# A change to a kernel

A Trainium2 kernel in Tile. Each change is traced through the code before it is run; then its result is given, and at the end why.

## The inputs

From the reference program:

~~~python
kernel_name = 'mk_xattn_ffn_d1_seqx_r2_b63e39'
~~~

The reference program's inputs, by name, type and shape:

~~~text
x: float32 [8, 1024, 1024]
ctx_2048: float32 [8, 64, 1024]
mask_BxS2_bk0: bool [8, 64]
L0_ffn_factors: float32 [8, 1024, 1024]
L0_ffn_bias: float32 [1024]
~~~

## The kernel

This version passes the check below.

~~~python
import math
from contextlib import ExitStack
import concourse.bass as bass
import concourse.tile as tile
from concourse import mybir
from concourse.bass import ts
from concourse.masks import make_identity
from concourse._compat import with_exitstack
F32 = mybir.dt.float32
AF = mybir.ActivationFunctionType
ALU = mybir.AluOpType
AX = mybir.AxisListType
EPS = 1e-5
NEG = 1e30
@with_exitstack
def kernel_body(
    ctx: ExitStack,
    tc: tile.TileContext,
    x: bass.AP,
    mem: bass.AP,
    mask: bass.AP,
    factors: bass.AP,
    bias: bass.AP,
    out: bass.AP,
):
    nc = tc.nc
    P = 128
    B, S, D = x.shape
    M = mem.shape[1]
    R = factors.shape[0]
    Q = 32
    NA = P // Q
    DA = D // NA
    NC = DA // Q
    KH = NC // 2
    H = D // 2
    G = 4 * P
    NG = B * S // G
    GPB = S // G
    ISR = 1.0 / math.sqrt(R)
    xf = x.flatten_outer_dims()
    of = out.flatten_outer_dims()
    ctx.enter_context(tc.manual_schedule())
    const = ctx.enter_context(tc.tile_pool(name="const", bufs=1))
    xpool = ctx.enter_context(tc.tile_pool(name="xpool", bufs=12))
    big = ctx.enter_context(tc.tile_pool(name="big", bufs=9))
    work = ctx.enter_context(tc.tile_pool(name="work", bufs=1))
    small = ctx.enter_context(tc.tile_pool(name="small", bufs=3))
    psum = ctx.enter_context(tc.tile_pool(name="psum", bufs=4, space=bass.MemoryType.PSUM))
    spare = []
    def bank(name: str, tag: str = "ps"):
        if tag == "ps" and spare:
            spare.append(spare.pop(0))
            tag = spare[0]
        return psum.tile([P, 512], F32, tag=tag, name=name, bufs=4 if tag == "ps" else 2)
    def big_tile(shape, name: str):
        return big.tile(shape, F32, tag="big", name=name)
    ident = const.tile([P, P], F32, name="ident")
    make_identity(nc, ident)
    neghalf = const.tile([P, 4], F32, name="neghalf")
    nc.gpsimd.memset(neghalf, -0.5)
    mask_raw = const.tile([P, B, M], mask.dtype, name="mask_raw")
    maskf = const.tile([P, B, M], F32, name="maskf")
    valid = const.tile([P, B], F32, name="valid")
    bias_bc = const.tile([P, D], F32, name="bias_bc")
    st = {}
    def load_memory(b: int, eng):
        m = work.tile([P, D], F32, tag="mem", name=f"mem_{b}")
        eng.dma_start(m[:M], mem[b])
        eng.dma_start(m[M:], mem[b])
        st["mem", b] = m
    def centre_memory(b: int, eng):
        m = st["mem", b]
        mc = xpool.tile([P, D], F32, tag="x", name=f"memc_{b}")
        msum = small.tile([P, 1], F32, tag="msum", name=f"msum_{b}")
        nc.scalar.activation(mc[:M], m[:M], AF.Copy, accum_out=msum[:M])
        mneg = small.tile([P, 1], F32, tag="mneg", name=f"mneg_{b}")
        nc.gpsimd.tensor_scalar_mul(mneg[:M], msum[:M], -1.0 / D)
        nc.scalar.activation(mc[:M], m[:M], AF.Identity, bias=mneg[:M])
        mb = work.tile([P, M // Q, DA], F32, tag="memb", name=f"memb_{b}")
        for a in range(NA):
            for g in range(M // Q):
                eng.dma_start(mb[ts(a, Q), g, :], mc[ts(g, Q), ts(a, DA)])
        st["memb", b] = mb
    def transpose_memory(b: int):
        mT = work.tile([P, NC, M], F32, tag="memT", name=f"memT_{b}")
        mb = st.pop(("memb", b)).rearrange("p g (i c) -> p g c i", i=Q)
        nc.vector.transpose(mT.rearrange("p c (g j) -> p g c j", j=Q), mb)
        st["memT", b] = mT
    def load_blocks(g: int, eng):
        for h in range(2):
            xb = big_tile([P, 8, DA], f"xb_{g}_{h}")
            t0 = g * G + h * 2 * P
            for a in range(NA):
                eng.dma_start(
                    xb[ts(a, Q)],
                    xf[t0 : t0 + 2 * P, ts(a, DA)].rearrange("(t j) d -> j t d", j=Q),
                )
            st["xb", g, h] = xb
    def load_rows(g: int, eng):
        for t in range(4):
            xt = xpool.tile([P, D], F32, tag="x", name=f"x_{g}_{t}")
            eng.dma_start(xt, xf[ts(4 * g + t, P), :])
            st["x", g, t] = xt
    def row_sums(g: int):
        s1 = small.tile([P, 4], F32, tag="s1", name=f"sum_{g}")
        junk = work.tile([P, D], F32, tag="junk", name=f"junk_{g}")
        for t in range(4):
            nc.scalar.activation(junk, st["x", g, t], AF.Copy, accum_out=s1[:, t : t + 1])
        nmean = small.tile([P, 4], F32, tag="nmean", name=f"nmean_{g}")
        nc.gpsimd.tensor_scalar_mul(nmean, s1, -1.0 / D)
        st["nmean", g] = nmean
    def row_squares(g: int):
        nmean = st.pop(("nmean", g))
        ss = small.tile([P, 4], F32, tag="ss", name=f"ss_{g}")
        junk = work.tile([P, D], F32, tag="junk", name=f"junk2_{g}")
        for t in range(4):
            nc.scalar.activation(
                junk, st["x", g, t], AF.Square, bias=nmean[:, t : t + 1], accum_out=ss[:, t : t + 1]
            )
        rs = small.tile([P, 4], F32, tag="rs", name=f"rs_{g}")
        nc.gpsimd.tensor_scalar_add(rs, ss, D * EPS)
        nc.gpsimd.tensor_tensor(rs, rs, neghalf, ALU.pow)
        st["rs", g] = rs
    def transpose_blocks(g: int, h: int):
        xb = st["xb", g, h]
        xT = big_tile([P, NC, 8 * Q], f"xT_{g}_{h}")
        nc.vector.transpose(
            xT.rearrange("p c (t j) -> p t c j", j=Q), xb.rearrange("p t (i c) -> p t c i", i=Q)
        )
        st["xb", g, h] = xT
    def scores(g: int):
        mT = st["memT", g // GPB]
        ps = bank(f"scT_{g}")
        for c in range(NC):
            for h in range(2):
                nc.tensor.matmul(
                    ps[ts(h, M), : 2 * P],
                    mT[:, c, :],
                    st["xb", g, h][:, c, :],
                    start=(c == 0),
                    stop=(c == NC - 1),
                )
        scT = work.tile([P, 2 * P], F32, tag="scT", name=f"scTs_{g}")
        nc.scalar.copy(scT, ps[:, : 2 * P])
        st.pop(("xb", g, 0)), st.pop(("xb", g, 1))
        st["scT", g] = scT
    def scores_back(g: int):
        scT = st.pop(("scT", g))
        ps = bank(f"sc_{g}")
        for q in range(2):
            nc.tensor.transpose(ps[:, ts(q, P)], scT[:, ts(q, P)], ident)
        st["sc", g] = ps
    def softmax(g: int):
        b = g // GPB
        sc = st.pop(("sc", g))[:, : 2 * P].rearrange("p (q h m) -> p q h m", q=2, h=2)
        rs = st.pop(("rs", g)).rearrange("p (h q) -> p q h", h=2)
        s = work.tile([P, 2, 2, M], F32, tag="sm", name=f"sm_{g}")
        nc.vector.tensor_tensor(
            s, sc, rs.unsqueeze(3).broadcast_to([P, 2, 2, M]), ALU.mult
        )
        s4 = s.rearrange("p q h m -> p (q h) m")
        nc.vector.tensor_tensor(
            s4, s4, maskf[:, b, :].unsqueeze(1).broadcast_to([P, 4, M]), ALU.add
        )
        nmax = small.tile([P, 4], F32, tag="nmax", name=f"nmax_{g}")
        nc.vector.tensor_reduce(nmax, s4, AX.X, ALU.max, negate=True)
        e = work.tile([P, 4, M], F32, tag="e", name=f"e_{g}")
        den = small.tile([P, 4], F32, tag="den", name=f"den_{g}")
        for k in range(4):
            nc.scalar.activation(
                e[:, k], s4[:, k], AF.Exp, bias=nmax[:, k : k + 1], accum_out=den[:, k : k + 1]
            )
        st["e", g], st["den", g] = e, den
    def weights_back(g: int):
        b = g // GPB
        e = st.pop(("e", g)).rearrange("p k m -> p (k m)")
        rden = small.tile([P, 4], F32, tag="rden", name=f"rden_{g}")
        nc.vector.reciprocal(rden, st.pop(("den", g)))
        st["rden", g] = rden
        ps = bank(f"eTp_{g}")
        for q in range(2):
            nc.tensor.transpose(ps[:, ts(q, P)], e[:, ts(q, P)], ident)
        eT = work.tile([P, 2, P], F32, tag="eT", name=f"eT_{g}")
        nc.scalar.mul(eT.rearrange("p q t -> p (q t)"), ps[:, : 2 * P], valid[:, b : b + 1])
        st["eT", g] = eT
    def read_out(g: int, q: int):
        m = st["mem", g // GPB]
        eT = st["eT", g]
        for n in range(2):
            for h in range(2):
                ps = bank(f"ro_{g}_{q}_{n}_{h}")
                nc.tensor.matmul(
                    ps, eT[ts(h, M), q, :], m[ts(h, M), ts(n, H)], start=True, stop=True
                )
                st["ro", g, q, n, h] = ps
    def residual(g: int, q: int):
        rden = st["rden", g]
        for n in range(2):
            for h in range(2):
                xt = st["x", g, 2 * h + q][:, ts(n, H)]
                k = 2 * q + h
                nc.vector.scalar_tensor_tensor(
                    xt, st.pop(("ro", g, q, n, h)), rden[:, k : k + 1], xt, ALU.mult, ALU.add
                )
    def norm_stats(g: int, q: int):
        mv = small.tile([P, 2, 2], F32, tag="mv", name=f"mv_{g}_{q}")
        for h in range(2):
            xt = st["x", g, 2 * h + q]
            stats = small.tile([P, 2, 6], F32, tag="stats", name=f"st_{g}_{q}_{h}")
            for n in range(2):
                nc.vector.bn_stats(stats[:, n, :], xt[:, ts(n, H)])
            nc.vector.bn_aggr(mv[:, h, :], stats)
        rstd = small.tile([P, 2], F32, tag="rstd", name=f"rstd_{g}_{q}")
        nc.gpsimd.tensor_scalar_add(rstd, mv[:, :, 1], EPS)
        nc.gpsimd.tensor_tensor(rstd, rstd, neghalf[:, :2], ALU.pow)
        nb = small.tile([P, 2], F32, tag="nb", name=f"nb_{g}_{q}")
        nc.gpsimd.tensor_tensor(nb, mv[:, :, 0], rstd, ALU.mult)
        nc.gpsimd.tensor_scalar_mul(nb, nb, -1.0)
        st["norm", g, q] = rstd, nb
    def normalize(g: int, q: int):
        rstd, nb = st.pop(("norm", g, q))
        h2 = big_tile([P, 2, D], f"h_{g}_{q}")
        for h in range(2):
            nc.scalar.activation(
                h2[:, h, :],
                st["x", g, 2 * h + q],
                AF.Identity,
                bias=nb[:, h : h + 1],
                scale=rstd[:, h : h + 1],
            )
        st["h", g, q] = h2
    def add_bias(g: int, q: int):
        for h in range(2):
            xt = st["x", g, 2 * h + q]
            nc.gpsimd.tensor_add(xt, xt, bias_bc)
    def relayout(g: int, q: int, eng):
        h2 = st.pop(("h", g, q))
        hb = big_tile([P, 2, 4, DA], f"hb_{g}_{q}")
        for t in range(4):
            for a in range(NA):
                eng.dma_start(hb[ts(a, Q), :, t, :], h2[ts(t, Q), :, ts(a, DA)])
        st["hb", g, q] = hb
    def transpose_rows(g: int, q: int):
        hb = st.pop(("hb", g, q))
        hT = big_tile([P, 2, NC, P], f"hT_{g}_{q}")
        for h in range(2):
            nc.vector.transpose(
                hT[:, h].rearrange("p c (t j) -> p t c j", j=Q),
                hb[:, h].rearrange("p t (i c) -> p t c i", i=Q),
            )
        st["hT", g, q] = hT
    def combine_rows(g: int, q: int, which=(1, 2, 4, 3)):
        hT = st["hT", g, q]
        a11, a12 = hT[:, 0, :KH], hT[:, 0, KH:]
        a21, a22 = hT[:, 1, :KH], hT[:, 1, KH:]
        if which[0] == 1:
            s1, s2, s4 = (
                work.tile([P, KH, P], F32, tag=f"s_{k}", name=f"s{k}_{g}_{q}") for k in (1, 2, 4)
            )
            st["ops", g, q] = {
                1: (a11, "b11"),
                5: (s1, "t1"),
                6: (s2, "t2"),
                3: (s4, "b22"),
                7: (a21, "t3"),
                2: (a12, "b21"),
                4: (a22, "t4"),
            }
            st["s", g, q] = s1, s2, s4
        s1, s2, s4 = st["s", g, q]
        for k in which:
            if k == 1:
                nc.vector.tensor_add(s1, a21, a22)
            if k == 2:
                nc.vector.tensor_sub(s2, s1, a11)
            if k == 4:
                nc.vector.tensor_sub(s4, a12, s2)
            if k == 3:
                nc.vector.tensor_sub(a21, a11, a21)
    wq = {}
    UNITS = [(1, "u", True), (5, "v", True), (6, "u", False), (3, "v", False),
             (7, "u", False), (2, "z", True), (4, "u", False)]
    GIVES = {1: (0, 0), 5: (1, 1), 6: (0, 1), 3: (0, 1), 7: (1, 1), 2: (0, 0), 4: (1, 0)}
    def product(g: int, q: int, u: int):
        p, key, first = UNITS[u]
        lhs, rhs = st["ops", g, q][p]
        if first:
            st["y", g, q, key] = bank(f"y{key}_{g}_{q}", "ps" if key == "z" else key)
        ps = st["y", g, q, key]
        for c in range(KH):
            nc.tensor.matmul(
                ps,
                lhs[:, c, :],
                wq[rhs][:, c, :],
                start=(first and c == 0),
                stop=(c == KH - 1),
                skip_group_check=True,
            )
    def give(g: int, q: int, u: int):
        p, key, _ = UNITS[u]
        h, n = GIVES[p]
        xt = st["x", g, 2 * h + q][:, ts(n, H)]
        nc.vector.scalar_tensor_tensor(xt, st["y", g, q, key], ISR, xt, ALU.mult, ALU.add)
    def store(g: int, q: int, eng):
        for h in range(2):
            t = 2 * h + q
            eng.dma_start(of[ts(4 * g + t, P), :], st.pop(("x", g, t)))
    for key in ("b11", "t2", "b22", "b21", "t1", "t3", "t4"):
        wq[key] = const.tile([P, KH, H], F32, name=key)
    QUADS = [("b11", "t2"), ("b21", "b22")]
    NS = NC // 2
    def load_factor(step: int, r: int):
        f = big_tile([P, 2, D], f"f_{step}_{r}")
        nc.sync.dma_start(
            f, factors[r].rearrange("(p c) e -> p c e", c=NC)[:, 2 * step : 2 * step + 2, :]
        )
        return f
    def sum_on_pe(f, first: bool, last: bool, banks):
        for c in range(2):
            for n in range(2):
                nc.tensor.matmul(banks[c, n], ident, f[:, c, ts(n, H)], start=first, stop=last)
    def combine_factors(step: int):
        c = slice(2 * (step % 2), 2 * (step % 2) + 2)
        w = {key: tile[:, c, :] for key, tile in wq.items()}
        if step < 2:
            nc.vector.tensor_sub(w["t1"], w["t2"], w["b11"])
        else:
            nc.vector.tensor_sub(w["t3"], w["b22"], wq["t2"][:, c, :])
            nc.vector.tensor_sub(w["t2"], w["b22"], w["t1"])
            nc.vector.tensor_sub(w["t4"], w["b21"], w["t2"])
    nc.scalar.dma_start(
        mask_raw.rearrange("p b m -> p (b m)"),
        mask.rearrange("b m -> (b m)").partition_broadcast(P),
    )
    load_memory(0, nc.scalar)
    load_blocks(0, nc.sync)
    load_rows(0, nc.scalar)
    nc.scalar.dma_start(bias_bc, bias.partition_broadcast(P))
    nc.vector.tensor_copy(maskf, mask_raw)
    nc.vector.tensor_reduce(valid, maskf, AX.X, ALU.max)
    nc.vector.tensor_scalar(maskf, maskf, NEG, -NEG, ALU.mult, ALU.add)
    done = set()
    def unit(g: int, q: int, u: int):
        product(g, q, u)
        give(g, q, u)
        done.add((g, q, u))
    def beside(i: int, s: int):
        if (i, s) == (0, 0):
            centre_memory(0, nc.scalar)
            row_sums(0)
            transpose_blocks(0, 0)
            transpose_blocks(0, 1)
        if (i, s) == (0, 1):
            transpose_memory(0)
            row_squares(0)
        if (i, s) == (0, 2):
            scores(0)
        if (i, s) == (0, 3):
            scores_back(0)
            softmax(0)
        if (i, s) == (1, 0):
            weights_back(0)
            read_out(0, 0)
            residual(0, 0)
        if (i, s) == (1, 1):
            norm_stats(0, 0)
            read_out(0, 1)
            normalize(0, 0)
            relayout(0, 0, nc.sync)
            residual(0, 1)
        if (i, s) == (1, 2):
            norm_stats(0, 1)
            normalize(0, 1)
            add_bias(0, 0)
            relayout(0, 1, nc.scalar)
        if (i, s) == (1, 3):
            transpose_rows(0, 0)
            add_bias(0, 1)
        if (i, s) == (2, 0):
            combine_rows(0, 0)
            unit(0, 0, 0)
            transpose_rows(0, 1)
        if (i, s) == (2, 1):
            unit(0, 0, 1)
        if (i, s) == (2, 2):
            combine_rows(0, 1, (1,))
            unit(0, 1, 0)
            load_blocks(1, nc.sync)
        if (i, s) == (2, 3):
            unit(0, 1, 1)
            load_rows(1, nc.scalar)
        if (i, s) == (3, 1):
            transpose_blocks(1, 0)
            row_sums(1)
        if (i, s) == (3, 2):
            transpose_blocks(1, 1)
            row_squares(1)
    for step in range(NS):
        left, right = (wq[key][:, 2 * (step % 2) : 2 * (step % 2) + 2, :] for key in QUADS[step // 2])
        sums = {(c, n): bank(f"sum_{step}_{c}_{n}") for c in range(2) for n in range(2)}
        first = None
        for s in range(4):
            f = load_factor(step, s)
            fp = load_factor(step, 4 + s)
            sum_on_pe(fp, s == 0, s == 3, sums)
            if s == 0:
                first = f
            else:
                for n, w in enumerate((left, right)):
                    nc.vector.tensor_add(w, (first if s == 1 else f)[:, :, ts(n, H)], f[:, :, ts(n, H)] if s == 1 else w)
            spare[:] = ["u", "v"]
            beside(step, s)
            spare.clear()
        for n, w in enumerate((left, right)):
            for c in range(2):
                nc.vector.tensor_add(w[:, c, :], sums[c, n], w[:, c, :])
        combine_factors(step)
    for g in range(NG):
        n, m = g + 1, g + 2
        more, most = n < NG, m < NG
        bn = n // GPB
        if g > 0:
            store(g - 1, 1, nc.sync)
        if most:
            load_blocks(m, nc.sync)
            load_rows(m, nc.sync)
        for k in range(14):
            q, u = divmod(k, 7)
            if (g, q, u) not in done:
                product(g, q, u)
            if k == 0:
                if g > 0:
                    combine_rows(g, 0, (4, 3))
                if more:
                    scores(n)
            if k == 1:
                if g > 0:
                    transpose_rows(g, 1)
                if more:
                    scores_back(n)
            if k == 2 and more:
                softmax(n)
            if k == 3:
                if more:
                    weights_back(n)
                if g > 0:
                    combine_rows(g, 1, (1, 2))
            if k == 4:
                if more:
                    read_out(n, 0)
                if most:
                    row_sums(m)
                combine_rows(g, 1, (4, 3) if g > 0 else (2, 4, 3))
                if g > 0:
                    add_bias(g, 1)
            if k == 5 and more:
                residual(n, 0)
            if k == 6 and more:
                norm_stats(n, 0)
                read_out(n, 1)
            if k == 7:
                store(g, 0, nc.sync)
                if more:
                    normalize(n, 0)
                    relayout(n, 0, nc.sync)
                    residual(n, 1)
                if m % GPB == 0 and most:
                    load_memory(m // GPB, nc.sync)
            if k == 8 and more:
                norm_stats(n, 1)
                add_bias(n, 0)
                normalize(n, 1)
                relayout(n, 1, nc.sync)
            if k == 9 and most:
                transpose_blocks(m, 0)
                row_squares(m)
                if m % GPB == 0:
                    centre_memory(m // GPB, nc.sync)
            if k == 10 and most:
                transpose_blocks(m, 1)
            if k == 12 and more:
                transpose_rows(n, 0)
            if k == 13:
                if more:
                    combine_rows(n, 0, (1, 2))
                if most and m % GPB == 0:
                    transpose_memory(m // GPB)
            if (g, q, u) not in done:
                give(g, q, u)
    store(NG - 1, 1, nc.sync)
_INS = ["x", "ctx_2048", "mask_BxS2_bk0", "L0_ffn_factors", "L0_ffn_bias"]
_OUTS = [((8, 1024, 1024), "float32")]
def kernel(**inputs):
    import numpy as _np
    import concourse.bacc as _bacc
    import concourse.tile as _tile
    from concourse import mybir as _mybir
    from concourse.bass_utils import run_bass_kernel_spmd as _run
    nc = _bacc.Bacc("TRN2", target_bir_lowering=False, num_devices=1)
    arrays, args = {}, []
    for name in _INS:
        a = _np.ascontiguousarray(inputs[name])
        arrays[f"in_{name}_dram"] = a
        args.append(nc.dram_tensor(f"in_{name}_dram", a.shape, _mybir.dt.from_np(a.dtype), kind="ExternalInput").ap())
    for i, (shape, dtype) in enumerate(_OUTS):
        dt = _mybir.dt.from_np(_np.dtype(dtype))
        args.append(nc.dram_tensor(f"out_{i}_dram", shape, dt, kind="ExternalOutput").ap())
    with _tile.TileContext(nc) as tc:
        kernel_body(tc, *args)
    r = _run(nc, [arrays], core_ids=[0])
    got = tuple(r.results[0][f"out_{i}_dram"] for i in range(len(_OUTS)))
    return got[0]
~~~

## The check

Each version is built for the chip and then run in the instruction-level simulator with its race detector on. The run must end, and the outputs must be finite and agree with the reference within bounds. A version can fail by a data race, a semaphore race, a deadlock, NaN or inf, wrong values, a read of memory that it has not written, or a refusal by the build. The simulator fills memory that was never written with NaN and refuses most reads of bytes that still belong to an earlier tile. Tile gives a tile its slot at its first write; tiles of one tag take their slots in the order in which the code first writes them, while other ready work may be reordered; a deadlock over slots is found when the kernel is built.

## Change 1, to the kernel above

~~~diff
--- before.py
+++ after.py
@@ -46,13 +46,14 @@
     big = ctx.enter_context(tc.tile_pool(name="big", bufs=9))
     work = ctx.enter_context(tc.tile_pool(name="work", bufs=1))
     small = ctx.enter_context(tc.tile_pool(name="small", bufs=3))
-    psum = ctx.enter_context(tc.tile_pool(name="psum", bufs=4, space=bass.MemoryType.PSUM))
-    spare = []
-    def bank(name: str, tag: str = "ps"):
-        if tag == "ps" and spare:
-            spare.append(spare.pop(0))
-            tag = spare[0]
-        return psum.tile([P, 512], F32, tag=tag, name=name, bufs=4 if tag == "ps" else 2)
+    psum = ctx.enter_context(tc.tile_pool(name="psum", bufs=1, space=bass.MemoryType.PSUM))
+    COMMON = ["ps0", "ps1", "ps2", "ps3"]
+    ring = list(COMMON)
+    def bank(name: str, tag: str = ""):
+        if not tag:
+            ring.append(ring.pop(0))
+            tag = ring[-1]
+        return psum.tile([P, 512], F32, tag=tag, name=name)
     def big_tile(shape, name: str):
         return big.tile(shape, F32, tag="big", name=name)
     ident = const.tile([P, P], F32, name="ident")
@@ -69,7 +70,7 @@
         eng.dma_start(m[:M], mem[b])
         eng.dma_start(m[M:], mem[b])
         st["mem", b] = m
-    def centre_memory(b: int, eng):
+    def centre_memory(b: int):
         m = st["mem", b]
         mc = xpool.tile([P, D], F32, tag="x", name=f"memc_{b}")
         msum = small.tile([P, 1], F32, tag="msum", name=f"msum_{b}")
@@ -77,15 +78,14 @@
         mneg = small.tile([P, 1], F32, tag="mneg", name=f"mneg_{b}")
         nc.gpsimd.tensor_scalar_mul(mneg[:M], msum[:M], -1.0 / D)
         nc.scalar.activation(mc[:M], m[:M], AF.Identity, bias=mneg[:M])
-        mb = work.tile([P, M // Q, DA], F32, tag="memb", name=f"memb_{b}")
-        for a in range(NA):
-            for g in range(M // Q):
-                eng.dma_start(mb[ts(a, Q), g, :], mc[ts(g, Q), ts(a, DA)])
-        st["memb", b] = mb
+        st["memc", b] = mc
     def transpose_memory(b: int):
+        mc = st.pop(("memc", b))
+        ps = bank(f"memTp_{b}")
+        for c in range(NC):
+            nc.tensor.transpose(ps[:, ts(c, M)], mc[:M, c::NC], ident[:M, :M])
         mT = work.tile([P, NC, M], F32, tag="memT", name=f"memT_{b}")
-        mb = st.pop(("memb", b)).rearrange("p g (i c) -> p g c i", i=Q)
-        nc.vector.transpose(mT.rearrange("p c (g j) -> p g c j", j=Q), mb)
+        nc.scalar.copy(mT.rearrange("p c m -> p (c m)"), ps)
         st["memT", b] = mT
     def load_blocks(g: int, eng):
         for h in range(2):
@@ -129,6 +129,26 @@
             xT.rearrange("p c (t j) -> p t c j", j=Q), xb.rearrange("p t (i c) -> p t c i", i=Q)
         )
         st["xb", g, h] = xT
+    def transpose_rows_pe(src, n: int, banks_of: int, put):
+        for c0 in range(0, NC, banks_of):
+            ps = bank("tp")
+            for c in range(banks_of):
+                for t in range(n):
+                    nc.tensor.transpose(ps[:, ts(c * n + t, P)], src[t][:, c0 + c :: NC], ident)
+            nc.scalar.copy(put(c0), ps)
+    def transpose_x_pe(g: int, h: int):
+        xT = big_tile([P, NC, 2 * P], f"xT_{g}_{h}")
+        flat = xT.rearrange("p c t -> p (c t)")
+        rows = [st["x", g, 2 * h + t] for t in range(2)]
+        transpose_rows_pe(rows, 2, 2, lambda c0: flat[:, c0 * 2 * P : (c0 + 2) * 2 * P])
+        st["xb", g, h] = xT
+    def transpose_h_pe(g: int, q: int):
+        h2 = st.pop(("h", g, q))
+        hT = big_tile([P, 2, NC, P], f"hT_{g}_{q}")
+        for h in range(2):
+            flat = hT[:, h].rearrange("p c t -> p (c t)")
+            transpose_rows_pe([h2[:, h]], 1, 4, lambda c0: flat[:, c0 * P : (c0 + 4) * P])
+        st["hT", g, q] = hT
     def scores(g: int):
         mT = st["memT", g // GPB]
         ps = bank(f"scT_{g}")
@@ -218,13 +238,17 @@
         nc.gpsimd.tensor_tensor(nb, mv[:, :, 0], rstd, ALU.mult)
         nc.gpsimd.tensor_scalar_mul(nb, nb, -1.0)
         st["norm", g, q] = rstd, nb
-    def normalize(g: int, q: int):
+    def normalize(g: int, q: int, chunks: bool = True):
         rstd, nb = st.pop(("norm", g, q))
         h2 = big_tile([P, 2, D], f"h_{g}_{q}")
         for h in range(2):
+            src, dst = st["x", g, 2 * h + q], h2[:, h, :]
+            if chunks:
+                src = src.rearrange("p (a i c) -> p a c i", a=NA, c=NC)
+                dst = dst.rearrange("p (a c i) -> p a c i", a=NA, c=NC)
             nc.scalar.activation(
-                h2[:, h, :],
-                st["x", g, 2 * h + q],
+                dst,
+                src,
                 AF.Identity,
                 bias=nb[:, h : h + 1],
                 scale=rstd[:, h : h + 1],
@@ -247,7 +271,7 @@
         for h in range(2):
             nc.vector.transpose(
                 hT[:, h].rearrange("p c (t j) -> p t c j", j=Q),
-                hb[:, h].rearrange("p t (i c) -> p t c i", i=Q),
+                hb[:, h].rearrange("p t (c i) -> p t c i", i=Q),
             )
         st["hT", g, q] = hT
     def combine_rows(g: int, q: int, which=(1, 2, 4, 3)):
@@ -286,7 +310,7 @@
         p, key, first = UNITS[u]
         lhs, rhs = st["ops", g, q][p]
         if first:
-            st["y", g, q, key] = bank(f"y{key}_{g}_{q}", "ps" if key == "z" else key)
+            st["y", g, q, key] = bank(f"y{key}_{g}_{q}", "" if key == "z" else f"{key}{q}")
         ps = st["y", g, q, key]
         for c in range(KH):
             nc.tensor.matmul(
@@ -334,9 +358,7 @@
         mask.rearrange("b m -> (b m)").partition_broadcast(P),
     )
     load_memory(0, nc.scalar)
-    load_blocks(0, nc.sync)
-    load_rows(0, nc.scalar)
-    nc.scalar.dma_start(bias_bc, bias.partition_broadcast(P))
+    load_rows(0, nc.sync)
     nc.vector.tensor_copy(maskf, mask_raw)
     nc.vector.tensor_reduce(valid, maskf, AX.X, ALU.max)
     nc.vector.tensor_scalar(maskf, maskf, NEG, -NEG, ALU.mult, ALU.add)
@@ -346,80 +368,97 @@
         give(g, q, u)
         done.add((g, q, u))
     def beside(i: int, s: int):
+        if (i, s) == (0, -1):
+            centre_memory(0)
+            transpose_memory(0)
+            transpose_x_pe(0, 0)
+            transpose_x_pe(0, 1)
+            scores(0)
+            row_sums(0)
+            row_squares(0)
         if (i, s) == (0, 0):
-            centre_memory(0, nc.scalar)
-            row_sums(0)
-            transpose_blocks(0, 0)
-            transpose_blocks(0, 1)
+            scores_back(0)
         if (i, s) == (0, 1):
-            transpose_memory(0)
-            row_squares(0)
+            softmax(0)
+            nc.scalar.dma_start(bias_bc, bias.partition_broadcast(P))
         if (i, s) == (0, 2):
-            scores(0)
-        if (i, s) == (0, 3):
-            scores_back(0)
-            softmax(0)
-        if (i, s) == (1, 0):
             weights_back(0)
             read_out(0, 0)
             residual(0, 0)
-        if (i, s) == (1, 1):
+        if (i, s) == (0, 3):
             norm_stats(0, 0)
             read_out(0, 1)
-            normalize(0, 0)
-            relayout(0, 0, nc.sync)
             residual(0, 1)
+        if (i, s) == (1, 0):
+            normalize(0, 0, False)
+            norm_stats(0, 1)
+            transpose_h_pe(0, 0)
+        if (i, s) == (1, 1):
+            add_bias(0, 0)
+            normalize(0, 1, False)
+            transpose_h_pe(0, 1)
         if (i, s) == (1, 2):
-            norm_stats(0, 1)
-            normalize(0, 1)
-            add_bias(0, 0)
-            relayout(0, 1, nc.scalar)
+            combine_rows(0, 0)
+            load_rows(1, nc.sync)
         if (i, s) == (1, 3):
-            transpose_rows(0, 0)
             add_bias(0, 1)
+            combine_rows(0, 1, (1,))
         if (i, s) == (2, 0):
-            combine_rows(0, 0)
             unit(0, 0, 0)
-            transpose_rows(0, 1)
+            unit(0, 0, 1)
         if (i, s) == (2, 1):
-            unit(0, 0, 1)
+            transpose_x_pe(1, 0)
         if (i, s) == (2, 2):
-            combine_rows(0, 1, (1,))
+            transpose_x_pe(1, 1)
+            row_sums(1)
+        if (i, s) == (2, 3):
+            scores(1)
+            row_squares(1)
+        if (i, s) == (3, 0):
+            scores_back(1)
+            softmax(1)
+        if (i, s) == (3, 1):
+            weights_back(1)
+            read_out(1, 0)
+            residual(1, 0)
+        if (i, s) == (3, 2):
+            norm_stats(1, 0)
+            read_out(1, 1)
+            normalize(1, 0)
+            relayout(1, 0, nc.scalar)
+            residual(1, 1)
+        if (i, s) == (3, 3):
+            norm_stats(1, 1)
+            normalize(1, 1)
+            relayout(1, 1, nc.scalar)
             unit(0, 1, 0)
-            load_blocks(1, nc.sync)
-        if (i, s) == (2, 3):
             unit(0, 1, 1)
-            load_rows(1, nc.scalar)
-        if (i, s) == (3, 1):
-            transpose_blocks(1, 0)
-            row_sums(1)
-        if (i, s) == (3, 2):
-            transpose_blocks(1, 1)
-            row_squares(1)
     for step in range(NS):
-        left, right = (wq[key][:, 2 * (step % 2) : 2 * (step % 2) + 2, :] for key in QUADS[step // 2])
-        sums = {(c, n): bank(f"sum_{step}_{c}_{n}") for c in range(2) for n in range(2)}
-        first = None
+        c2 = slice(2 * (step % 2), 2 * (step % 2) + 2)
+        w2 = [wq[key][:, c2, :] for key in QUADS[step // 2]]
+        sums = {(c, n): bank(f"sum_{step}_{c}_{n}", COMMON[2 * c + n]) for c in range(2) for n in range(2)}
+        ring[:] = ["u0", "v0", "u1", "v1"] if step < 2 else ["u1", "v1"]
+        beside(step, -1)
+        before = None
         for s in range(4):
             f = load_factor(step, s)
             fp = load_factor(step, 4 + s)
             sum_on_pe(fp, s == 0, s == 3, sums)
-            if s == 0:
-                first = f
-            else:
-                for n, w in enumerate((left, right)):
-                    nc.vector.tensor_add(w, (first if s == 1 else f)[:, :, ts(n, H)], f[:, :, ts(n, H)] if s == 1 else w)
-            spare[:] = ["u", "v"]
+            if s > 0:
+                for n, w in enumerate(w2):
+                    nc.vector.tensor_add(w, w if before is None else before[:, :, ts(n, H)], f[:, :, ts(n, H)])
+            before = f if s == 0 else None
             beside(step, s)
-            spare.clear()
-        for n, w in enumerate((left, right)):
+        for n, w in enumerate(w2):
             for c in range(2):
                 nc.vector.tensor_add(w[:, c, :], sums[c, n], w[:, c, :])
         combine_factors(step)
+    ring[:] = COMMON
     for g in range(NG):
         n, m = g + 1, g + 2
         more, most = n < NG, m < NG
-        bn = n // GPB
+        attend = more and n > 1
+        fresh = most and m % GPB == 0
         if g > 0:
             store(g - 1, 1, nc.sync)
         if most:
@@ -432,60 +471,61 @@
             if k == 0:
                 if g > 0:
                     combine_rows(g, 0, (4, 3))
-                if more:
+                if attend:
                     scores(n)
             if k == 1:
                 if g > 0:
                     transpose_rows(g, 1)
-                if more:
+                if attend:
                     scores_back(n)
-            if k == 2 and more:
+            if k == 2 and attend:
                 softmax(n)
             if k == 3:
-                if more:
+                if attend:
                     weights_back(n)
                 if g > 0:
                     combine_rows(g, 1, (1, 2))
             if k == 4:
-                if more:
+                if attend:
                     read_out(n, 0)
                 if most:
                     row_sums(m)
                 combine_rows(g, 1, (4, 3) if g > 0 else (2, 4, 3))
                 if g > 0:
                     add_bias(g, 1)
-            if k == 5 and more:
+            if k == 5 and attend:
                 residual(n, 0)
-            if k == 6 and more:
+            if k == 6 and attend:
                 norm_stats(n, 0)
                 read_out(n, 1)
             if k == 7:
+                if fresh:
+                    load_memory(m // GPB, nc.sync)
                 store(g, 0, nc.sync)
-                if more:
+                if attend:
                     normalize(n, 0)
                     relayout(n, 0, nc.sync)
                     residual(n, 1)
-                if m % GPB == 0 and most:
-                    load_memory(m // GPB, nc.sync)
             if k == 8 and more:
-                norm_stats(n, 1)
+                if attend:
+                    norm_stats(n, 1)
                 add_bias(n, 0)
-                normalize(n, 1)
-                relayout(n, 1, nc.sync)
+                if attend:
+                    normalize(n, 1)
+                    relayout(n, 1, nc.sync)
             if k == 9 and most:
                 transpose_blocks(m, 0)
+                if fresh:
+                    centre_memory(m // GPB)
                 row_squares(m)
-                if m % GPB == 0:
-                    centre_memory(m // GPB, nc.sync)
             if k == 10 and most:
                 transpose_blocks(m, 1)
+            if k == 11 and fresh:
+                transpose_memory(m // GPB)
             if k == 12 and more:
                 transpose_rows(n, 0)
-            if k == 13:
-                if more:
-                    combine_rows(n, 0, (1, 2))
-                if most and m % GPB == 0:
-                    transpose_memory(m // GPB)
+            if k == 13 and more:
+                combine_rows(n, 0, (1, 2))
             if (g, q, u) not in done:
                 give(g, q, u)
     store(NG - 1, 1, nc.sync)
~~~

### Trace

**1. Hunks in order.**
- PSUM pool: `bufs=1`, tags `ps0`..`ps3` and `u0`,`u1`,`v0`,`v1`. `bank` rotates `ring`.
- Memory: the `memb` DMA path goes. PE transposes into `memTp`, and a scalar copy fills `memT`.
- New `transpose_rows_pe`, `transpose_x_pe`, `transpose_h_pe`.
- `normalize` gains `chunks`; `transpose_rows` reads `(c i)`.
- `product` takes tags `u{q}`/`v{q}`.
- Prologue: no `load_blocks(0)`; `bias_bc` is loaded later.
- `beside`: most stages move; group 1's attention moves in; the `combine_rows` calls and all `unit` calls but `unit(0, 0, 0)` move.
- Factor loop: `before` replaces `first`; `ring` is set per step.
- Main loop: `attend`, `fresh`, reordered memory calls.

**2. Shapes.** M=64, D=1024, NC=8, KH=4, DA=256, G=512, NG=16, GPB=2. PSUM holds eight tags of one 2 KiB bank each, exactly the eight banks the Trainium skill's PSUM page gives. SBUF only loses `memb`, so no space sum is needed.

**3. Do the new transposes give the old layout?** Old `memT[a*32+i, c, g*32+j]` = `mc[g*32+j, a*256+i*8+c]`, which is feature `p*8+c`. New: `mc[:M, c::NC]` is [64,128], and its transpose puts feature `p*8+c` on partition p, 64 columns per c, 512 in all. The layouts are equal.

For x: n=2, banks_of=2, columns `(c*2+t)*128`; the copy goes to `flat[:, c0*256:(c0+2)*256]`, token `t*128+row`, as before. For h: n=1, banks_of=4, 512 columns, `hT[:, h, c, :]`. Each bank is filled by plain transposes and nothing accumulates there, so the bit clearing is harmless.

**4. Does `chunks` agree with its consumer?** With chunks, `h2` is stored `(a c i)`, `relayout` copies 256 columns per a, and `transpose_rows` reads `(c i)`. Group 0 uses `False` with `transpose_h_pe`, which strides the natural order. Groups 1 onward use the default with `transpose_rows`. No group mixes them.

**5. Factor sums.** s=0 sets `before=f0`; s=1 writes `w=f0+f1`; s=2 and s=3 add to `w`. PE adds factors 4..7. The values match the old code.

**6. PSUM ring.** Step 0: `memTp` u0; eight `tp` v0,u1,v1,u0,v0,u1,v1,u0; `scT_0` v0; `sc_0` u1; `eTp_0` v1; `read_out(0,0)` u0,v0,u1,v1. Each earlier holder is read before its successor in code.

Steps 2 and 3 have only u1,v1. `read_out(1,0)` asks for u1,v1,u1,v1 while `residual(1,0)` comes afterwards. Does the third matmul hang? It waits for the first residual on VectorE, which needs only the first matmul, `rden` and x. No earlier VectorE instruction depends on the third matmul. It stalls and proceeds. `unit(0,1,0)` then takes u1 after `residual(1,1)`.

Main loop with attend: scT ps0, sc ps1, eTp ps2, ro ps3,ps0,ps1,ps2, yz ps3 (waits for the k=5 residual), then ro ps0..ps3. The same argument closes these.

**7. `big` (9 slots) and `xpool` (12).** Live big tiles before g=0: hT_0_0, hT_0_1, hb_1_0, hb_1_1; with xb_2_0 and xb_2_1, six; one xT in flight makes seven. hT_0_0 ends at k=6, before hT_1_0 at k=12. This fits.

xpool at g=0 holds x_0, x_1, x_2 = 12; `memc_1` at k=9 waits for `store(0, 0)` at k=7, which stands earlier. A middle trip, g=2, m=4, is the same. At the last trip, g=15, `more` is false.

**8. `mem` and `memT` with one slot.** `load_memory` at k=7 follows `read_out(n,1)` at k=6 (or (3,2) for n=1). `transpose_memory` at k=11 follows `scores(n)` at k=0. `scores` of the new batch comes in the next trip. Closed.

**9. The `s_1` tag, in pool `work` with `bufs=1`.** Writers: `combine_rows(0, 0)` now at (1,2) writes `s1_0_0`, `s2_0_0` and `s4_0_0`. `combine_rows(0, 1, (1,))` now at (1,3) writes `s1_0_1` by `nc.vector.tensor_add(s1, a21, a22)`. Reader of `s1_0_0`: `5: (s1, "t1")`, which is `product(0,0,1)`, now in `unit(0, 0, 1)` at (2,0).

So the second write to the single slot stands in code before the last read of the first. Can that read happen while VectorE waits? `product(0,0,1)` runs c=0..3 over `wq["t1"][:, c, :]`. Columns c=2,3 come from `nc.vector.tensor_sub(w["t1"], w["t2"], w["b11"])` in `combine_factors(1)`. That follows the VectorE adds of `sums` at the end of step 1, and all of these stand after `beside(1, 3)`.

The cycle: VectorE's `s1_0_1` add waits for the slot; the slot waits for PE's `product(0,0,1)`; that waits for `t1` chunks 2,3; those are VectorE instructions behind the `s1_0_1` add.

The old order was (2,0) combine and unit 0, (2,1) unit 1, (2,2) `combine_rows(0, 1, (1,))`: the read preceded the second write, and `t1` was complete by then.

**10. Could the scheduler break the cycle?** It would have to lift the step-1 sums and `combine_factors(1)` over the stuck add on VectorE. The kernel enters `tc.manual_schedule()`, whose definition is not printed; the name points to each engine keeping the code's order. Unlike the ring stalls of step 6, which cross engines, this cycle passes through one engine's own order. ScalarE/VectorE queues are strict FIFO in the Trainium skill's PSUM page, so once emitted in that order nothing on the chip undoes it.

**11. Other `s_*` uses.** `combine_rows(0,1,(2,4,3))` at g=0 k=4 follows the read of s2 (k=2) and of s4 (k=3). k=13 `(1, 2)` follows k=8 and k=9. Only (1,3) is out of place.

**12. Remaining places.** `bias_bc` is loaded at (0,1) and read at (1,1). `rs` for group 1 comes from (2,3), before softmax at (3,0). `add_bias(1,1)` at g=1 k=4 follows its normalize. All close.

**13. Weighing.** Layouts, banks and values hold. The one fault is the single `s_1` slot claimed at (1,3) before its former tile's reader can run, a cycle through VectorE's order that the build should find as a deadlock over slots. The doubt is whether ready VectorE work may pass the stuck add. The forecast is a deadlock.

Verdict before the run: it deadlocks (chance of passing: 22 in 100).

### Result

The version deadlocked.

~~~text
DeadlockException: Deadlock detected!
Tile s1_0_1_451 (needed by I-454, InstTensorTensor from kernel.py::298) is waiting for a slot of tag 's_1' of pool 'work' (bufs=1); all of that tag's slots are held by s1_0_0_424.
Tile sum_2_0_0_460 (needed by I-468, InstMatmult from kernel.py::346) is waiting for a slot of tag 'ps0' of pool 'psum' (bufs=1); all of that tag's slots are held by sum_1_0_0_319.
If the tiles on a line above must be live at the same time, raise bufs= for their tag or give some of them another tag.
  line 549, in kernel: with _tile.TileContext(nc) as tc:
~~~

## Trying a fix

Step 9 found this fault. I-454, the first write of `s1_0_1`, waits for the one `s_1` slot held by `s1_0_0`. The `ps0` line, where `sum_2_0_0` waits for `sum_1_0_0`, is downstream. The write can stand after `unit(0, 0, 1)`, the last reader's unit.

~~~diff
--- before.py
+++ after.py
@@ -403,8 +403,8 @@
         if (i, s) == (1, 3):
             add_bias(0, 1)
-            combine_rows(0, 1, (1,))
         if (i, s) == (2, 0):
             unit(0, 0, 0)
             unit(0, 0, 1)
+            combine_rows(0, 1, (1,))
         if (i, s) == (2, 1):
             transpose_x_pe(1, 0)
~~~

At (2,0) `t1` is complete and `give(0, 0, 1)` already makes VectorE wait for the product that reads `s1_0_0`, so the moved add brings no new wait. It still precedes `unit(0, 1, 1)` at (3,3) and the rest of the combine at k=4. `hT_0_1` was live throughout, so `big` counts stay as they were. The remaining risk is a second fault behind the first, such as the two-tag ring in steps 2 and 3; its waits appear to close. Chance of passing: 88 in 100.

The patched version passed the check.

The pass confirms that the moved add clears the slot wait and that nothing behind it fails the check; the patched version was not run on a chip. "downstream" leaves out that I-468 also stands on PE before the product, so the `ps0` line is a link of the cycle too. The patch cures the order and gives up only the add's place beside step 1. Just before `unit(0, 1, 0)` at (3,3) is another place.

## Why change 1 failed

Tile gives a tile of a `bufs=1` tag its slot only when the tile before it is released, and the release waits for that tile's last reader. The second write must therefore not hold up work that this reader needs. The kernel before the change had the same single slot; its protection was the order of the calls alone, with the reading unit at (2, 1) and the next write at (2, 2).

On a chip. The build stops while the instructions are being ordered, so no program exists and nothing reaches a chip.

The trace in hindsight. The forecast was right, and step 9 decided it. Its cycle through `t1` holds by the code, but it misses a second edge: PE stopped at I-468 for `ps0`, ahead of the product, while the VectorE adds that free that bank stand behind I-454.

Step 6, "Main loop with attend: scT ps0", is wrong for the first attended trip. At g=0 the first `z` bank takes ps0, `memTp_1` at k=11 takes ps1 and the second `z` bank at k=12 takes ps2, so g=1 starts at ps3. An attended trip takes 13 banks, or 14 where `fresh` holds and `transpose_memory` takes one, so the labels move by one or by two; step 6 leaves out the second `z` bank and `memTp`. The patched version passed with this rotation.

Step 7, "makes seven", is six: hT_0_0 ends at k=6, before the first xT at k=9.

Step 10 rested on the unprinted meaning of `manual_schedule()`; the result settles that nothing lifted the later VectorE work over I-454.

To carry over. When a change moves the first write of a tile, find the last reader of the tile whose slot it takes. If that reader stands later in code, as for the third matmul of `read_out(1, 0)`, the write may still wait safely, but where each engine keeps the code's order, as under `tc.manual_schedule()`, only if nothing that the reader needs, directly or through another engine, stands behind the waiting write on its engine.
